# A change to a kernel

A Trainium2 kernel in raw Bass. Each change is traced through the code before it is run; then its result is given, and at the end why.

## The inputs

From the reference program:

~~~python
kernel_name = 'mk_recurrent_d1_jaxref_r8_073b31'
_drawn_inputs = setup_inputs
def setup_inputs(seed: int=0):
    np.random.seed(seed)
    _w = jnp.asarray
    def _L0_attn_setup():
        import jax, jax.numpy as jnp
        import numpy as np
        D_MODEL = 256
        NHEAD = 16
        LN_EPS = 1e-05
        key = jax.random.key(seed)
        ks = jax.random.split(key, 6)
        scale = 1.0 / np.sqrt(D_MODEL)
        return {'x': jax.random.normal(ks[0], (4, 512, D_MODEL), dtype=jnp.float32), 'Wq': jax.random.normal(ks[1], (D_MODEL, D_MODEL), dtype=jnp.float32) * scale, 'Wv': jax.random.normal(ks[2], (D_MODEL, D_MODEL), dtype=jnp.float32) * scale, 'Wg': jax.random.normal(ks[3], (D_MODEL, D_MODEL), dtype=jnp.float32) * scale, 'Wo': jax.random.normal(ks[4], (D_MODEL, D_MODEL), dtype=jnp.float32) * scale, 'beta': jnp.full((NHEAD,), -0.2, dtype=jnp.float32), 'ln_g': jnp.ones((D_MODEL,), dtype=jnp.float32), 'ln_b': jnp.zeros((D_MODEL,), dtype=jnp.float32)}
    _L0_attn_in = _L0_attn_setup()
    def _L0_ffn_setup():
        import jax, jax.numpy as jnp
        import numpy as np
        NUM_EXPERTS = 8
        TOP_K = 2
        key = jax.random.key(seed)
        ks = jax.random.split(key, 5)
        B, L, D, H = (2, 256, 256, 512)
        return {'layer_input': jax.random.normal(ks[0], (B, L, D), jnp.float32), 'router_weight': jax.random.normal(ks[1], (NUM_EXPERTS, D), jnp.float32) * 0.02, 'w_in': jax.random.normal(ks[2], (NUM_EXPERTS, 2 * H, D), jnp.float32) * 0.02, 'w_out': jax.random.normal(ks[3], (NUM_EXPERTS, D, H), jnp.float32) * 0.02, 'bias': jax.random.normal(ks[4], (D,), jnp.float32) * 0.02}
    _L0_ffn_in = _L0_ffn_setup()
    _d = {'L0_attn_x': _L0_attn_in['x'], 'L0_attn_Wq': _L0_attn_in['Wq'], 'L0_attn_Wv': _L0_attn_in['Wv'], 'L0_attn_Wg': _L0_attn_in['Wg'], 'L0_attn_Wo': _L0_attn_in['Wo'], 'L0_attn_beta': _L0_attn_in['beta'], 'L0_attn_ln_g': _L0_attn_in['ln_g'], 'L0_attn_ln_b': _L0_attn_in['ln_b'], 'L0_ffn_router_weight': _L0_ffn_in['router_weight'], 'L0_ffn_w_in': _L0_ffn_in['w_in'], 'L0_ffn_w_out': _L0_ffn_in['w_out'], 'L0_ffn_bias': _L0_ffn_in['bias']}
    _x0 = _d['L0_attn_x']
    _d['L0_attn_x'] = jax.random.normal(jax.random.fold_in(jax.random.key(seed), 1), (8, 512, 256), dtype=_x0.dtype)
    del _x0
    return _d
def setup_inputs(seed=0):
    import zlib
    import numpy as np
    out = dict(_drawn_inputs(seed))
    spreads = {'L0_attn_beta': (-0.20000000298023224, 0.6),
     'L0_attn_ln_g': (1.0, 0.6),
     'L0_attn_ln_b': (0.0, 0.8)}
    factors = {'L0_attn_Wq': 6.976,
     'L0_attn_Wv': 6.883,
     'L0_attn_Wg': 7.312,
     'L0_attn_Wo': 6.877,
     'L0_ffn_router_weight': 8.0,
     'L0_ffn_w_in': 8.0,
     'L0_ffn_w_out': 8.0,
     'L0_ffn_bias': 37.82}
    for name, (base, spread) in spreads.items():
        noise = np.random.default_rng([zlib.crc32(name.encode()), seed]).standard_normal(out[name].shape)
        drawn = base * np.exp(spread * noise) if base else spread * noise
        out[name] = jnp.asarray(drawn.astype(out[name].dtype))
    for name, factor in factors.items():
        out[name] = (out[name] * factor).astype(out[name].dtype)
    return out
~~~

## The kernel

This version passes the check below. Parts that the changes do not touch are left out, as marked.

~~~python
from contextlib import ExitStack
import numpy as np
import concourse.bass as bass
from concourse import mybir
F32, F16, I32 = mybir.dt.float32, mybir.dt.float16, mybir.dt.int32
ALU, ACT, AX = mybir.AluOpType, mybir.ActivationFunctionType, mybir.AxisListType
P = 128
B, S, D = 8, 512, 256
T = B * S
NT = T // P
KD = D // P
TPC = S // P
CH = B
# ... lines 14 to 21 stand in the diff
META = 4
ROW = D + META
EW = KD * 2 * HID + KH * D
EARLY = CH - 2
PIECES = 4
# ... lines 27 to 32 stand in the diff
GROUPS = 2
GT = NT // GROUPS
GC = CH // GROUPS
WSCALE = 16.0
EPS = 1e-5
MASKED = -3.0e38
ROWS_OUT = TOPK * T
NO_ROW = float(ROWS_OUT + 1)
# ... lines 41 to 43 left out
def repeat(eng, peeled, end, stride, body):
    for i in range(0, peeled, stride):
        body(i)
    with eng.Fori(peeled, end - stride + 1, stride) as i:
        body(i)
def build(nc, x, wq, wv, wg, wo, beta, ln_g, ln_b, router, w_exp, bias, out):
    ctx = ExitStack()
    with ctx:
        def sb(name, shape, dt=F32):
            return ctx.enter_context(nc.sbuf_tensor(name, shape, dt))
        def sem(name):
            return ctx.enter_context(nc.semaphore(name))
        slots_dram = nc.dram_tensor("slots_dram", (SLOTS, ROW), F32).ap()
        y_dram = nc.dram_tensor("y_dram", (ROWS_OUT, D), F32).ap()
        w_raw = sb("w_raw", [P, E * EW])
        w_hi = w_raw[:, 0:E * EW // 2].bitcast(F16)
        w_lo = w_raw[:, E * EW // 2:E * EW].bitcast(F16)
        xst = w_raw[:, E * EW - NT * D:E * EW].rearrange("p (t d) -> p t d", d=D)
        rows_raw = sb("rows_raw", [P, NT * ROW])
# ... lines 63 to 66 left out
        WORK = 5 * KD * S + STAGES * PIECE
        work = sb("work", [P, WORK])
        at = [0]
        def part(raw, words):
            at[0] += words
            return raw[:, at[0] - words:at[0]]
        def recurrence_buffers(raw):
            n = KD * S
            return (part(raw, n).rearrange("p (m n) -> p m n", m=KD),
                    part(raw, n).rearrange("p (m n) -> p m n", m=KD),
                    part(raw, n // 2).bitcast(F16).rearrange("p (m n) -> p m n", m=KD),
                    part(raw, n // 2).bitcast(F16).rearrange("p (m n) -> p m n", m=KD))
        z = part(work, KD * S).rearrange("p (j d) -> p j d", d=D)
        gate = part(work, KD * S).rearrange("p (m n) -> p m n", m=KD)
        x_early = work[:, at[0]:WORK].rearrange("p (t d) -> p t d", d=D)
        early_buffers = recurrence_buffers(work)
        wst = part(work, STAGES * PIECE).rearrange("p (s n) -> p s n", s=STAGES)
# ... lines 84 to 102 stand in the diff
                for _ in range(CH)]
        x_late = part(w_raw, (CH - X_EARLY) * TPC * D).rearrange("p (t d) -> p t d", d=D)
        late_buffers = recurrence_buffers(w_raw)
        assert at[0] <= E * EW
        res = [a[:, :, 0, :] for a in y_in]
        def x_of(c):
            return (x_early[:, c * TPC:(c + 1) * TPC, :] if c < X_EARLY else
                    x_late[:, (c - X_EARLY) * TPC:(c - X_EARLY + 1) * TPC, :])
        at[0] = (E - 3) * EW // 2
# ... lines 112 to 123 left out
        blk_s, blk_row_f, blk_e8 = [routing((BLOCKS,), "b") for _ in range(3)]
        tok_row = routing((NT,), "t")
        blk_of = routing((BLOCKS,), "b")
        top, least, pos = [[routing((NT,), "t") for c in range(TOPK)] for _ in range(3)]
        th = routing((NT,), "t")
        not_before = routing((P,), "k", dt=F16, words=P // 2)
        ones16 = routing((P,), "k", dt=F16, words=P // 2)
        n_blk_i = routing((E,), "e", dt=I32)
        n_e, n_blk, blk_end, region, base = [routing((E,), "e") for _ in range(5)]
# ... lines 133 to 139 stand in the diff
        cols = sb("cols", [P, 4, KD])
        neg_half = sb("neg_half", [P, TPC])
        spare = sb("spare", [P, 7])
# ... lines 143 to 152 stand in the diff
        AB = [bankA, bankB]
# ... lines 154 to 161 stand in the diff
        rt_loaded, wat_loaded, cols_loaded, bias_loaded = map(
            sem, ("rt_loaded", "wat_loaded", "cols_loaded", "bias_loaded"))
        wst_loaded = [sem(f"wst_loaded{i}") for i in range(STAGES)]
        consts, pool_step = sem("consts"), sem("pool_step")
        rt_hi, rt_split = sem("rt_hi"), sem("rt_split")
        lam_th, lam_ready, bias_halved = sem("lam_th"), sem("lam_ready"), sem("bias_halved")
        wat_hi_ready, wat_lo_ready = sem("wat_hi_ready"), sem("wat_lo_ready")
        bn_done, x_var, x_rstd, x_norm = map(sem, ("bn_done", "x_var", "x_rstd", "x_norm"))
        xt_ps, xt_hi_ready, xt_lo_ready = map(sem, ("xt_ps", "xt_hi_ready", "xt_lo_ready"))
        logits_done, route_step, chosen_ready, ranks_done = map(
            sem, ("logits_done", "route_step", "chosen_ready", "ranks_done"))
        tops_ready, th_ready, routed = map(sem, ("tops_ready", "th_ready", "routed"))
        blocks_ready, rows_scattered, pads_filled = map(
            sem, ("blocks_ready", "rows_scattered", "pads_filled"))
        v_ps, q_ps, g_ps, yt_ps, zt_ps, o_ps = map(
            sem, ("v_ps", "q_ps", "g_ps", "yt_ps", "zt_ps", "o_ps"))
        states_ready, prod_ready, ybn_done, y_var, y_rstd, z_ready = map(
            sem, ("states_ready", "prod_ready", "ybn_done", "y_var", "y_rstd", "z_ready"))
        w_ready, gate_ready, p_ready, p_hi_ready, p_lo_ready, s_ready = map(
# ... lines 181 to 193 stand in the diff
        stored = sem("stored")
        x_v = x.rearrange("(t p) d -> p t d", p=P)
        out_v = out.rearrange("(t p) d -> p t d", p=P)
        y_v = y_dram.rearrange("(t p c) d -> p t c d", p=P, c=TOPK)
        slots_v = slots_dram.rearrange("(n p) r -> p n r", p=P)
        w_exp_v = w_exp.rearrange("p (n w) -> p n w", w=PIECE)
        block = ctx.enter_context(nc.Block())
        @block.sync
        def _(sp):
            def load_x(g):
                for i in range(2):
                    if not isinstance(g, int) or g >= 2:
                        sp.wait_ge(x_loaded[i], g * 8)
                    sp.dma_start(xst[:, bass.ds(g * TPC + i * TPC, TPC), :],
                                 x_v[:, bass.ds(g * TPC + i * TPC, TPC), :]).then_inc(x_loaded[i], 16)
            repeat(sp, 2, CH, 2, load_x)
            def load_w(c):
                for i in range(PIECES):
                    if not isinstance(c, int) or c * PIECES + i >= STAGES:
                        sp.wait_ge(w_lo_ready, c * PIECES + (i + 1 - STAGES))
                    sp.dma_start(wst[:, i % STAGES, :], w_exp_v[:, bass.ds(c * PIECES + i, 1), :].rearrange(
                        "p a w -> p (a w)")).then_inc(wst_loaded[i % STAGES], 16)
# ... lines 216 to 252 stand in the diff
                if c < X_POOL:
                    sp.wait_ge(pool_added, c + 1)
                else:
                    sp.wait_ge(dve_added, c + 1 - X_POOL)
                sp.dma_start(out_v[:, c * TPC:(c + 1) * TPC, :], res[c]).then_inc(stored, 16)
            sp.wait_ge(stored, 16 * CH)
        @block.gpsimd
        def _(pool):
            n = [0]
            def step(ins):
                n[0] += 1
                ins.then_inc(pool_step, 1)
                pool.wait_ge(pool_step, n[0])
# ... lines 266 to 278 left out
            def rstd(i, var_ready, count, out_ready):
# ... lines 280 to 283 left out
                pool.tensor_tensor(stat[i][:, 2, :], stat[i][:, 2, :], stat[i][:, 1, :],
                                   ALU.mult).then_inc(out_ready, 1)
# ... lines 286 to 303 left out
            def scatter(first, end):
                for a in range(first, end):
                    slot, row = scatters[a]
                    if a % (TOPK * GT) == 0:
                        pool.wait_ge(routed, a // (TOPK * GT) + 1)
                    pool.indirect_dma_start(
                        out=slots_dram, out_offset=bass.IndirectOffsetOnAxis(slot, 0),
                        in_=row, in_offset=None,
                        bounds_check=SLOTS - 1, oob_is_err=False).then_inc(rows_scattered, 16)
            done = SCATTERS_FIRST
            scatter(0, done)
            for c in range(EARLY):
                if c >= 1:
                    pool.wait_ge(z_ready, c)
                rstd(0, y_var, c + 1, y_rstd)
                end = min(done + SCATTERS_EACH, N_SCATTERS)
# ... lines 320 to 366 stand in the diff
                pool.tensor_tensor(res[c], res[c], x_of(c), ALU.add).then_inc(pool_added, 1)
            def sum_y(c):
                pool.wait_ge(y_loaded[c], 16)
                pool.tensor_tensor(res[c], y_in[c][:, :, 0, :], y_in[c][:, :, 1, :], ALU.add)\
                    .then_inc(pool_sum, 1)
            for c in range(EARLY, CH):
                pool.wait_ge(z_ready, c)
                rstd(0, y_var, c + 1, y_rstd)
                if c == EARLY:
# ... lines 376 to 380 left out
        def _(act):
            act.dma_start(rt_st[:, :, :], router).then_inc(rt_loaded, 16)
# ... lines 383 to 390 left out
            act.activation(rt[:, :, 0, :], rt_st[:, :, :], ACT.Copy, scale=WSCALE).then_inc(rt_hi, 1)
            def norm_x(g):
                i = g % AHEAD
                act.wait_ge(x_rstd, g + 1)
                for j in range(g * TPC, (g + 1) * TPC):
                    last = act.activation(rows[:, j, 0:D], xst[:, j, :], ACT.Identity,
                                          bias=stat[i][:, 2, j % TPC:j % TPC + 1],
                                          scale=stat[i][:, 1, j % TPC:j % TPC + 1])
                last.then_inc(x_norm, 1)
            def high_xt(g, i):
                act.wait_ge(xt_ps, g + 1)
                act.activation(xnT[:, g, 0:KD, :], AB[i][:, :, :], ACT.Copy).then_inc(xt_hi_ready, 1)
            def route_gates(g):
                tiles = slice(g * GT, (g + 1) * GT)
                act.wait_ge(tops_ready, g + 1)
                act.activation(th[:, tiles], th[:, tiles], ACT.Tanh, scale=0.5 / WSCALE).then_inc(th_ready, 1)
            norm_x(0)
            act.wait_ge(cols_loaded, 48)
            act.activation(cols[:, 3, :], cols[:, 0, :], ACT.Tanh, scale=0.5).then_inc(lam_th, 1)
# ... lines 410 to 420 left out
            def affine(c, buffers=early_buffers):
                _, w, _, _ = buffers
                act.wait_ge(zt_ps, c)
                if not isinstance(c, int) or c >= 2:
                    act.wait_ge(p_lo_ready, KD * (c - 1))
                for m in range(KD):
                    act.activation(w[:, m, :], bankD[:, m, :], ACT.Identity, bias=cols[:, 2, m:m + 1],
                                   scale=cols[:, 1, m:m + 1]).then_inc(w_ready, 1)
            def split_p(c, buffers=early_buffers):
                _, w, p_hi, _ = buffers
                if not isinstance(c, int) or c >= 2:
                    act.wait_ge(o_ps, c - 1)
                for m in range(KD):
                    act.wait_ge(p_ready, KD * (c - 1) + m + 1)
                    act.activation(p_hi[:, m, :], w[:, m, :], ACT.Copy).then_inc(p_hi_ready, 1)
            def convert_w(c, i):
                act.wait_ge(wst_loaded[i % STAGES], c * (PIECES // STAGES * 16) + (i // STAGES * 16 + 16))
                act.activation(w_hi[:, bass.ds((c * PIECES + i) * PIECE, PIECE)], wst[:, i % STAGES, :],
                               ACT.Copy, scale=WSCALE).then_inc(w_hi_ready, 1)
            def keep_s(c):
                act.wait_ge(o_ps, c)
                act.activation(s_all[:, bass.ds(c * TPC - TPC, TPC), :].rearrange("p t d -> p (t d)"),
                               bankC[:, :, :].rearrange("p a b -> p (a b)"), ACT.Copy,
                               scale=1.0 / WSCALE).then_inc(s_ready, 1)
            def silu_moe(*chunks):
                for c in chunks:
# ... lines 447 to 450 left out
                    act.activation(res[c], res[c], ACT.Silu).then_inc(moe_silu, 1)
            def recur(c, convert=True, between=(), buffers=early_buffers, last_early=False):
# ... lines 453 to 459 left out
                act.activation(gate, bankC[:, :, :], ACT.Silu, scale=1.0 / WSCALE).then_inc(gate_ready, 1)
# ... lines 461 to 469 left out
                for j in range(TPC):
                    last = act.activation(z[:, j, :], bankD[:, j // 2, j % 2 * D:j % 2 * D + D],
                                          ACT.Identity, bias=stat[0][:, 2, j:j + 1],
                                          scale=stat[0][:, 1, j:j + 1])
                last.then_inc(z_ready, 1)
                if later:
                    keep_s(c)
            def high_slots(b, i, first):
                act.wait_ge(slot_t_ps, b + 1)
# ... lines 479 to 509 stand in the diff
            split_p(CH, late_buffers)
            silu_moe(*range(len(SUMS_POOL) + 1, CH))
        @block.vector
        def _(dve):
            n = [0]
            def step(ins):
# ... lines 516 to 532 left out
            def low_xt(g, i):
                dve.wait_ge(xt_hi_ready, g + 1)
                dve.tensor_tensor(xnT[:, g, KD:2 * KD, :], AB[i][:, :, :], xnT[:, g, 0:KD, :],
                                  ALU.subtract).then_inc(xt_lo_ready, 1)
# ... lines 537 to 539 left out
            dve.scalar_tensor_tensor(rt[:, :, 1, :], rt_st[:, :, :], WSCALE, rt[:, :, 0, :],
                                     ALU.mult, ALU.subtract).then_inc(rt_split, 1)
# ... lines 542 to 546 left out
            def choose(g):
                tiles = slice(g * GT, (g + 1) * GT)
# ... lines 549 to 563 left out
                dve.tensor_tensor(chosen[:, g, :, :].rearrange("p e t -> p t e"), oh[0][:, tiles, :],
                                  oh[1][:, tiles, :], ALU.add).then_inc(chosen_ready, 1)
# ... lines 566 to 574 left out
            def place(g):
                tiles = slice(g * GT, (g + 1) * GT)
# ... lines 577 to 589 left out
                dve.tensor_scalar(rows[:, tiles, D + 2], th[:, tiles], -0.5 / WSCALE, 0.5 / WSCALE,
                                  ALU.mult, ALU.add).then_inc(routed, 1)
                if g == 0:
                    step(dve.tensor_tensor(base[:, :], region[:, :], run[:, 0, :, GT - 1], ALU.add))
            for g in range(CH):
# ... lines 595 to 597 left out
                if g == GC:
                    choose(0)
                    dve.wait_ge(wat_hi_ready, 1)
                    dve.scalar_tensor_tensor(wat_lo[:, :, :, :], wat_st, WSCALE, wat_hi[:, :, :, :],
                                             ALU.mult, ALU.subtract).then_inc(wat_lo_ready, 1)
# ... lines 603 to 614 left out
            def list_blocks():
                by_block = [P, BLOCKS, E]
                step(dve.tensor_tensor(blk_le[:, :, :], blk_end[:, :].unsqueeze(1).to_broadcast(by_block),
                                       blk_of[:, :].unsqueeze(2).to_broadcast(by_block), ALU.is_le))
                dve.tensor_tensor(blk_n[:, :, :], blk_le[:, :, :],
                                  n_blk[:, :].unsqueeze(1).to_broadcast(by_block), ALU.mult)
                step(dve.tensor_reduce(blk_e8[:, :], blk_le[:, :, :], AX.X, ALU.add))
                step(dve.tensor_reduce(blk_s[:, :], blk_n[:, :, :], AX.X, ALU.add))
# ... lines 623 to 634 stand in the diff
                states, _, _, _ = buffers
                later = not isinstance(c, int) or c >= 1
                dve.wait_ge(v_ps, c + 1)
                if later:
                    dve.wait_ge(yt_ps, c)
                for m in range(KD):
                    last = dve.tensor_tensor_scan(states[:, m, :], cols[:, 3, m:m + 1].to_broadcast([P, S]),
                                                  bankA[:, m, :], 0.0, ALU.mult, ALU.add)
# ... lines 643 to 648 left out
                dve.scalar_tensor_tensor(states, bankB[:, :, :], 1.0 / WSCALE ** 2, states,
                                         ALU.mult, ALU.mult).then_inc(prod_ready, 1)
# ... lines 651 to 671 left out
                for i in range(PIECES if convert else 0):
                    dve.wait_ge(w_hi_ready, c * PIECES + (i + 1))
                    piece = bass.ds((c * PIECES + i) * PIECE, PIECE)
                    dve.scalar_tensor_tensor(w_lo[:, piece], wst[:, i % STAGES, :], WSCALE, w_hi[:, piece],
                                             ALU.mult, ALU.subtract).then_inc(w_lo_ready, 1)
            def times_gate(c, buffers):
                _, w, p_hi, p_lo = buffers
                for m in range(KD):
# ... lines 680 to 682 left out
                    dve.tensor_tensor(w[:, m, :], w[:, m, :], gate[:, m, :], ALU.mult).then_inc(p_ready, 1)
                for m in range(KD):
                    dve.wait_ge(p_hi_ready, KD * (c - 1) + m + 1)
                    dve.tensor_tensor(p_lo[:, m, :], w[:, m, :], p_hi[:, m, :], ALU.subtract)\
                       .then_inc(p_lo_ready, 1)
            repeat(dve, 2, EARLY, 1, recur)
            dve.wait_ge(rows_scattered, 16 * N_SCATTERS)
            def low_slots(b, i):
# ... lines 691 to 731 stand in the diff
                   .then_inc(moe_sum, 1)
            def finish(c):
                dve.wait_ge(moe_silu, c + 1)
                if c < CH - 1:
                    dve.wait_ge(s_ready, c + 1)
                    dve.tensor_tensor(res[c], res[c], s_all[:, c * TPC:(c + 1) * TPC, :], ALU.mult)\
# ... lines 738 to 743 left out
            def add_x(c):
                dve.wait_ge(gated, c + 1)
                dve.wait_ge(x_early_loaded, 16 * X_EARLY)
                dve.wait_ge(x_late_loaded, 16)
                dve.tensor_tensor(res[c], res[c], x_of(c), ALU.add).then_inc(dve_added, 1)
# ... lines 749 to 764 left out
        def _(pe):
            def three(out_ap, pairs, hi_l, lo_l, hi_r, lo_r):
                todo = [(a(k), b(k)) for k in pairs for a, b in ((hi_l, hi_r), (hi_l, lo_r), (lo_l, hi_r))]
                for n, (lhsT, rhs) in enumerate(todo):
                    last = pe.matmul(out_ap, lhsT, rhs, start=(n == 0), stop=(n == len(todo) - 1))
                return last
# ... lines 771 to 816 left out
            project_half(bankC, 2, 0, 1).then_inc(g_ps, 1)
            for g in range(CH - 3, CH):
                route_x(g).then_inc(logits_done, 1)
            def transpose_z(c, after_blocks=False):
                pe.wait_ge(z_ready, c)
                if after_blocks:
                    pe.wait_ge(slot_lo_ready, BLOCKS)
# ... lines 824 to 828 left out
            def project_out(c, buffers):
                _, _, p_hi, p_lo = buffers
                pe.wait_ge(p_lo_ready, KD * c)
# ... lines 832 to 838 left out
            def recur(c, after_blocks=False, buffers=early_buffers, last=False):
                states, _, _, _ = buffers
# ... lines 841 to 843 left out
                project(bankB, 0, c).then_inc(q_ps, 1)
# ... lines 845 to 848 left out
                if later:
                    project(bankC, 2, c).then_inc(g_ps, 1)
# ... lines 851 to 862 left out
                    pe.wait_ge(gate_ready, c + 1)
                    project_out(c, buffers)
            project(bankA, 1, 0).then_inc(v_ps, 1)
            count_ranks(1)
            repeat(pe, 1, EARLY - 1, 1, recur)
# ... lines 868 to 928 stand in the diff
                recur(c, c == EARLY, late_buffers, c == CH - 1)
            transpose_z(CH)
            project_out(CH, late_buffers)
_OUT_SHAPE = (B, S, D)
def kernel(L0_attn_x, L0_attn_Wq, L0_attn_Wv, L0_attn_Wg, L0_attn_Wo, L0_attn_beta, L0_attn_ln_g,
# ... lines 934 to 961 left out
~~~

## The check

Each version is built for the chip and then run in the instruction-level simulator with its race detector on. The run must end, and the outputs must be finite and agree with the reference within bounds. A version can fail by a data race, a semaphore race, a deadlock, NaN or inf, wrong values, a read of memory that it has not written, or a refusal by the build. The simulator fills memory that was never written with NaN and refuses most reads of bytes that still belong to an earlier tile.

## Change 1, to the kernel above

~~~diff
--- before.py
+++ after.py
@@ -14,8 +14,7 @@
 NH = 16
 E, HID, TOPK = 8, 512, 2
 KH = HID // P
-BLOCK = 256
-SB = BLOCK // P
+BLOCK = P
 BLOCKS = (TOPK * T + E * (BLOCK - 1)) // BLOCK
 REGION = T + BLOCK
 SLOTS = E * REGION + BLOCK
@@ -27,6 +26,8 @@
 PIECE = E * EW // (EARLY * PIECES)
 STAGES = 4
 X_EARLY = 7
+DEEP = 4
+PAIRS = BLOCKS // 2
 AHEAD = 4
 X_POOL = 6
 SUMS_POOL = (1, 2, 3, 4)
@@ -84,19 +85,19 @@
         assert at[0] == WORK and X_EARLY * TPC * D == WORK - 2 * KD * S
         wat_st = work[:, 0:4 * KD * D].rearrange("p (a k d) -> p a k d", a=4, k=KD)
         at[0] = 0
-        slot_in = [part(rows_raw, SB * ROW).rearrange("p (s r) -> p s r", r=ROW) for _ in range(2)]
+        slot_in = part(rows_raw, DEEP * ROW).rearrange("p (s r) -> p s r", r=ROW)
         xT = [part(rows_raw, KD * BLOCK).bitcast(F16).rearrange("p (q n) -> p q n", q=2 * KD)
               for _ in range(2)]
-        sil = [part(rows_raw, 2 * BLOCK).rearrange("p (m n) -> p m n", m=2) for _ in range(2)]
-        g32 = [part(rows_raw, 2 * BLOCK).rearrange("p (m n) -> p m n", m=2) for _ in range(2)]
+        sil = [part(rows_raw, KH * BLOCK).rearrange("p (m n) -> p m n", m=KH) for _ in range(2)]
+        g32 = [part(rows_raw, KH * BLOCK).rearrange("p (m n) -> p m n", m=KH) for _ in range(2)]
         g_hi = [part(rows_raw, KH * BLOCK // 2).bitcast(F16).rearrange("p (m n) -> p m n", m=KH)
                 for _ in range(2)]
         g_lo = [part(rows_raw, KH * BLOCK // 2).bitcast(F16).rearrange("p (m n) -> p m n", m=KH)
                 for _ in range(2)]
-        ys = [part(rows_raw, SB * D).rearrange("p (s d) -> p s d", d=D) for _ in range(2)]
+        ys = part(rows_raw, DEEP * D).rearrange("p (s d) -> p s d", d=D)
         half_bias = part(rows_raw, D)
-        is_first, gate_c, dest_f = [[part(rows_raw, SB) for _ in range(2)] for _ in range(3)]
-        dest = [part(rows_raw, SB).bitcast(I32) for _ in range(2)]
+        is_first, gate_c, dest_f = [[part(rows_raw, 2) for _ in range(2)] for _ in range(3)]
+        dest = [part(rows_raw, 2).bitcast(I32) for _ in range(2)]
         assert at[0] <= NT * ROW
         at[0] = 0
         y_in = [part(w_raw, TPC * TOPK * D).rearrange("p (t c d) -> p t c d", t=TPC, c=TOPK)
@@ -133,7 +134,7 @@
         assert at[0] <= E * EW // 2
         wat_hi = sb("wat_hi", [P, 4, KD, D], F16)
         wat_lo = sb("wat_lo", [P, 4, KD, D], F16)
-        rt_st = sb("rt_st", [P, KD, E])
+        rt_st = work[:, 4 * KD * D:4 * KD * D + KD * E].rearrange("p (k e) -> p k e", k=KD)
         rt = sb("rt", [P, KD, 2, E], F16)
         ident32 = sb("ident32", [P, P])
         fill32 = sb("fill32", [P, ROW])
@@ -143,10 +144,9 @@
         bn = [sb(f"bn{i}", [P, TPC, 6]) for i in range(AHEAD)]
         mv = [sb(f"mv{i}", [P, TPC, 2]) for i in range(AHEAD)]
         stat = [sb(f"stat{i}", [P, 3, TPC]) for i in range(AHEAD)]
-        pad_row = sb("pad_row", [1, E], I32)
         blk_e = sb("blk_e", [P, BLOCKS])
-        blk_off = sb("blk_off", [1, BLOCKS], I32)
-        blk_row = sb("blk_row", [1, BLOCKS], I32)
+        blk_table = sb("blk_table", [65, BLOCKS], I32)
+        blk_off, blk_row, pad_row = blk_table[0:1, :], blk_table[32:33, :], blk_table[64:65, 0:E]
         pos_i = [sb(f"pos_i{c}", [P, NT], I32) for c in range(TOPK)]
         bankA, bankB, bankC, bankD = [
             ctx.enter_context(nc.psum_tensor(f"bank{n}", [P, 2, 512], F32)) for n in "ABCD"]
@@ -154,8 +154,8 @@
         logits_ps = bankD[:, 0, 0:NT * E].rearrange("p (t e) -> p t e", t=NT)
         rank_ps = bankD[:, 1, 0:E * NT].rearrange("p (g e t) -> p g e t", g=GROUPS, e=E)
         total_ps = bankD[:, 1, E * NT:2 * E * NT].rearrange("p (g e t) -> p g e t", g=GROUPS, e=E)
-        slots_ps = [bankD[:, i, :].rearrange("p (k n) -> p k n", k=KD) for i in range(2)]
-        first_slots_ps = bankB[:, 0, :].rearrange("p (k n) -> p k n", k=KD)
+        slots_ps = [bankD[:, i, 0:KD * BLOCK].rearrange("p (k n) -> p k n", k=KD) for i in range(2)]
+        first_slots_ps = bankB[:, 0, 0:KD * BLOCK].rearrange("p (k n) -> p k n", k=KD)
         def slots_ps_of(b, i):
             return first_slots_ps if isinstance(b, int) and b == 0 else slots_ps[i]
         x_loaded = [sem(f"x_loaded{i}") for i in range(2)]
@@ -181,13 +181,13 @@
             sem, ("w_ready", "gate_ready", "p_ready", "p_hi_ready", "p_lo_ready", "s_ready"))
         w_hi_ready, w_lo_ready = sem("w_hi_ready"), sem("w_lo_ready")
         x_early_loaded, x_late_loaded = sem("x_early_loaded"), sem("x_late_loaded")
-        slot_loaded = [sem(f"slot_loaded{i}") for i in range(2)]
+        slot_loaded = [sem(f"slot_loaded{i}") for i in range(DEEP)]
         slot_t_ps, slot_hi_ready, slot_lo_ready, h_ps, y_ps, y_sb = map(
             sem, ("slot_t_ps", "slot_hi_ready", "slot_lo_ready", "h_ps", "y_ps", "y_sb"))
         sil_ready, g_ready, g_hi_ready, g_split = map(
             sem, ("sil_ready", "g_ready", "g_hi_ready", "g_split"))
         meta_ready = sem("meta_ready")
-        y_scattered = [sem(f"y_scattered{i}") for i in range(2)]
+        y_scattered = [sem(f"y_scattered{i}") for i in range(DEEP)]
         y_loaded = [sem(f"y_loaded{c}") for c in range(CH)]
         pool_sum, moe_sum, moe_silu, gated, pool_added, dve_added = map(
             sem, ("pool_sum", "moe_sum", "moe_silu", "gated", "pool_added", "dve_added"))
@@ -216,37 +216,44 @@
             for c in range(3):
                 load_w(c)
             sp.wait_ge(blocks_ready, 1)
-            no_tokens = fill32[:, :].unsqueeze(1).to_broadcast([P, SB, ROW])
-            sp.dma_start(slots_v[:, E * REGION // P:, :], no_tokens).then_inc(pads_filled, 16)
+            sp.dma_start(slots_v[:, E * REGION // P, :], fill32[:, :]).then_inc(pads_filled, 16)
             for e in range(E):
                 row = sp.value_load(pad_row[0:1, e:e + 1], min_val=0, max_val=SLOTS - BLOCK)
-                sp.dma_start(slots_dram[bass.ds(row, BLOCK), :].rearrange("(s p) r -> p s r", p=P),
-                             no_tokens).then_inc(pads_filled, 16)
+                sp.dma_start(slots_dram[bass.ds(row, BLOCK), :], fill32[:, :]).then_inc(pads_filled, 16)
             with sp.Fori(3, EARLY) as c:
                 load_w(c)
             sp.wait_ge(pads_filled, 16 * (E + 1))
             sp.wait_ge(rows_scattered, 16 * N_SCATTERS)
-            def load_slots(b, i):
-                if not isinstance(b, int) or b >= 2:
-                    sp.wait_ge(slot_t_ps, b - 1)
-                    sp.wait_ge(meta_ready, b - 1)
+            def load_slots(q, j, again):
+                b, i = q * 2 + j % 2, j
+                if again:
+                    sp.wait_ge(slot_t_ps, b - (DEEP - 1))
+                    if j % 2 == 0:
+                        sp.wait_ge(meta_ready, q - 1)
                 row = sp.value_load(blk_row[0:1, bass.ds(b, 1)], min_val=0, max_val=E * REGION // P)
-                sp.dma_start(slot_in[i], slots_v[:, bass.ds(row, SB), :]).then_inc(slot_loaded[i], 16)
-            def two(b):
-                load_slots(b, 0)
-                load_slots(b + 1, 1)
-                for c in range(b - 2, min(b, X_EARLY)) if isinstance(b, int) and b >= 2 else ():
-                    if c == 0:
-                        sp.wait_ge(w_lo_ready, EARLY * PIECES)
-                        sp.wait_ge(p_lo_ready, KD * (EARLY - 1))
-                    tiles = slice(c * TPC, (c + 1) * TPC)
-                    sp.dma_start(x_early[:, tiles, :], x_v[:, tiles, :]).then_inc(x_early_loaded, 16)
-            repeat(sp, X_EARLY + 3, BLOCKS - 1, 2, two)
-            load_slots(BLOCKS - 1, (BLOCKS - 1) % 2)
+                sp.dma_start(slot_in[:, i, :], slots_v[:, bass.ds(row, 1), :].rearrange(
+                    "p a r -> p (a r)")).then_inc(slot_loaded[i], 16)
+            def load_pair(q, half, again=True):
+                load_slots(q, 2 * half, again)
+                load_slots(q, 2 * half + 1, again)
+            load_pair(0, 0, False)
+            load_pair(1, 1, False)
+            for q in range(2, X_EARLY + 2):
+                load_pair(q, q % 2)
+                c = q - 2
+                if c == 0:
+                    sp.wait_ge(w_lo_ready, EARLY * PIECES)
+                    sp.wait_ge(p_lo_ready, KD * (EARLY - 1))
+                tiles = slice(c * TPC, (c + 1) * TPC)
+                sp.dma_start(x_early[:, tiles, :], x_v[:, tiles, :]).then_inc(x_early_loaded, 16)
+            with sp.Fori(X_EARLY + 2, PAIRS - 1, 2) as q:
+                load_pair(q, 1)
+                load_pair(q + 1, 0)
+            load_slots(PAIRS, 2 * (PAIRS % 2), True)
             sp.wait_ge(y_ps, BLOCKS)
             sp.dma_start(x_late, x_v[:, X_EARLY * TPC:, :]).then_inc(x_late_loaded, 16)
-            sp.wait_ge(y_scattered[0], 16 * SB * ((BLOCKS + 1) // 2))
-            sp.wait_ge(y_scattered[1], 16 * SB * (BLOCKS // 2))
+            for i in range(DEEP):
+                sp.wait_ge(y_scattered[i], 16 * ((BLOCKS - i + DEEP - 1) // DEEP))
             for c in range(CH):
                 sp.dma_start(y_in[c], y_v[:, c * TPC:(c + 1) * TPC, :, :]).then_inc(y_loaded[c], 16)
             for c in range(CH):
@@ -320,47 +327,53 @@
                 scatter(done, end)
                 done = end
             n_meta = n[0]
-            def meta(b, i, first):
-                pool.wait_ge(slot_loaded[i], b * 8 + 16 if i == 0 else b * 8 + 8)
-                if not first:
-                    pool.wait_ge(y_sb, b - 1)
-                    pool.wait_ge(y_scattered[i], b * 16 if i == 0 else b * 16 - 16)
-                e_b = blk_e[:, bass.ds(b, 1)].to_broadcast([P, SB])
-                pool.tensor_tensor(is_first[i][:, :], slot_in[i][:, :, D], e_b, ALU.subtract)\
+            def meta(q, half, again, n_blocks=2):
+                b, w = q * 2, n_blocks
+                slots = slice(2 * half, 2 * half + w)
+                for i in range(2 * half, 2 * half + w):
+                    pool.wait_ge(slot_loaded[i], q * 8 + (16 - 16 * half))
+                if again:
+                    pool.wait_ge(y_sb, b - 2)
+                    for i in range(2 * half, 2 * half + 2):
+                        pool.wait_ge(y_scattered[i], q * 8 - 16 * half + 8 * half)
+                pool.tensor_tensor(is_first[half][:, 0:w], slot_in[:, slots, D], blk_e[:, bass.ds(b, w)],
+                                   ALU.subtract).then_inc(pool_step, 1)
+                pool.wait_ge(pool_step, q * 3 + n_meta + 1)
+                pool.tensor_tensor(spare[:, half:half + 1], spare[:, 6:7], spare[:, 6:7], ALU.add)
+                pool.tensor_scalar(is_first[half][:, 0:w], is_first[half][:, 0:w], 0.0, None, ALU.is_equal)\
                     .then_inc(pool_step, 1)
-                pool.wait_ge(pool_step, b * 3 + n_meta + 1)
-                pool.tensor_tensor(spare[:, i:i + 1], spare[:, 6:7], spare[:, 6:7], ALU.add)
-                pool.tensor_scalar(is_first[i][:, :], is_first[i][:, :], 0.0, None, ALU.is_equal)\
-                    .then_inc(pool_step, 1)
-                pool.wait_ge(pool_step, b * 3 + n_meta + 2)
-                pool.tensor_tensor(gate_c[i][:, :], slot_in[i][:, :, D + 1], is_first[i][:, :], ALU.mult)
-                pool.tensor_tensor(dest_f[i][:, :], slot_in[i][:, :, D + 3], is_first[i][:, :], ALU.subtract)\
-                    .then_inc(pool_step, 1)
-                pool.wait_ge(pool_step, b * 3 + n_meta + 3)
-                pool.tensor_tensor(gate_c[i][:, :], gate_c[i][:, :], slot_in[i][:, :, D + 2], ALU.add)
-                pool.tensor_copy(dest[i][:, :], dest_f[i][:, :]).then_inc(meta_ready, 1)
-            def scatter_y(b, i):
-                pool.wait_ge(y_sb, b + 1)
-                pool.wait_ge(meta_ready, b + 1)
-                pool.tensor_tensor(spare[:, 2 + i:3 + i], spare[:, 6:7], spare[:, 6:7], ALU.add)
-                for s in range(SB):
-                    pool.indirect_dma_start(
-                        out=y_dram, out_offset=bass.IndirectOffsetOnAxis(dest[i][:, s:s + 1], 0),
-                        in_=ys[i][:, s, :], in_offset=None,
-                        bounds_check=ROWS_OUT - 1, oob_is_err=False).then_inc(y_scattered[i], 16)
+                pool.wait_ge(pool_step, q * 3 + n_meta + 2)
+                pool.tensor_tensor(gate_c[half][:, 0:w], slot_in[:, slots, D + 1], is_first[half][:, 0:w],
+                                   ALU.mult)
+                pool.tensor_tensor(dest_f[half][:, 0:w], slot_in[:, slots, D + 3], is_first[half][:, 0:w],
+                                   ALU.subtract).then_inc(pool_step, 1)
+                pool.wait_ge(pool_step, q * 3 + n_meta + 3)
+                pool.tensor_tensor(gate_c[half][:, 0:w], gate_c[half][:, 0:w], slot_in[:, slots, D + 2],
+                                   ALU.add)
+                pool.tensor_copy(dest[half][:, 0:w], dest_f[half][:, 0:w]).then_inc(meta_ready, 1)
+            def scatter_y(q, j, half):
+                pool.wait_ge(y_sb, q * 2 + j + 1)
+                pool.wait_ge(meta_ready, q + 1)
+                pool.tensor_tensor(spare[:, 2 + j:3 + j], spare[:, 6:7], spare[:, 6:7], ALU.add)
+                i = 2 * half + j
+                pool.indirect_dma_start(
+                    out=y_dram, out_offset=bass.IndirectOffsetOnAxis(dest[half][:, j:j + 1], 0),
+                    in_=ys[:, i, :], in_offset=None,
+                    bounds_check=ROWS_OUT - 1, oob_is_err=False).then_inc(y_scattered[i], 16)
+            def scatter_pair(q, half, again=True, next_blocks=2):
+                scatter_y(q, 0, half)
+                meta(q + 1, 1 - half, again, next_blocks)
+                scatter_y(q, 1, half)
             pool.wait_ge(rows_scattered, 16 * N_SCATTERS)
-            meta(0, 0, True)
-            meta(1, 1, True)
-            scatter_y(0, 0)
-            with pool.Fori(2, BLOCKS - 2, 2) as b:
-                meta(b, 0, False)
-                scatter_y(b - 1, 1)
-                meta(b + 1, 1, False)
-                scatter_y(b, 0)
-            meta(BLOCKS - 1, 0, False)
-            scatter_y(BLOCKS - 2, 1)
-            scatter_y(BLOCKS - 1, 0)
-            n[0] += 3 * BLOCKS
+            meta(0, 0, False)
+            scatter_pair(0, 0, False)
+            with pool.Fori(1, PAIRS - 3, 2) as q:
+                scatter_pair(q, 1)
+                scatter_pair(q + 1, 0)
+            scatter_pair(PAIRS - 2, 1)
+            scatter_pair(PAIRS - 1, 0, next_blocks=1)
+            scatter_y(PAIRS, 0, PAIRS % 2)
+            n[0] += 3 * (PAIRS + 1)
             pool.wait_ge(x_early_loaded, 16 * X_EARLY)
             def add_x(c):
                 pool.wait_ge(gated, c + 1)
@@ -479,31 +492,29 @@
                 if not first:
                     act.wait_ge(h_ps, b * 2 - 2)
                 act.activation(xT[i][:, 0:KD, :], slots_ps_of(b, i), ACT.Copy).then_inc(slot_hi_ready, 1)
-            def halves(b, i, before, last=False):
-                for j in range(2):
-                    if j == 1 and not last:
-                        high_slots(b + 1, 1 - i, before == 0)
-                    act.wait_ge(h_ps, b * 2 + j + 1)
-                    if before >= 1:
-                        act.wait_ge(g_ready, b * 2 - 1 + j)
-                    act.activation(sil[j], AB[j][:, :, 0:BLOCK], ACT.Silu,
-                                   scale=1.0 / WSCALE).then_inc(sil_ready, 1)
-                    act.wait_ge(g_ready, b * 2 + j + 1)
-                    if before >= 2:
-                        act.wait_ge(y_ps, b - 1)
-                    act.activation(g_hi[i][:, 2 * j:2 * j + 2, :], g32[j], ACT.Copy)\
-                       .then_inc(g_hi_ready, 1)
+            def hidden_act(b, i, before, last=False):
+                act.wait_ge(h_ps, b * 2 + 1)
+                if before >= 2:
+                    act.wait_ge(g_ready, b - 1)
+                act.activation(sil[i], AB[i][:, 0, :].rearrange("p (m n) -> p m n", m=KH), ACT.Silu,
+                               scale=1.0 / WSCALE).then_inc(sil_ready, 1)
+                if not last:
+                    high_slots(b + 1, 1 - i, before == 0)
+                act.wait_ge(g_ready, b + 1)
+                if before >= 2:
+                    act.wait_ge(y_ps, b - 1)
+                act.activation(g_hi[i], g32[i], ACT.Copy).then_inc(g_hi_ready, 1)
             repeat(act, 1, EARLY - 1, 1, recur)
             recur(EARLY - 1, last_early=True)
             act.dma_start(half_bias, bias).then_inc(bias_loaded, 16)
-            halves(0, 0, 0)
+            hidden_act(0, 0, 0)
             act.wait_ge(bias_loaded, 16)
             act.activation(half_bias, half_bias, ACT.Copy, scale=0.5).then_inc(bias_halved, 1)
-            halves(1, 1, 1)
+            hidden_act(1, 1, 1)
             with act.Fori(2, BLOCKS - 2, 2) as b:
-                halves(b, 0, 2)
-                halves(b + 1, 1, 2)
-            halves(BLOCKS - 1, 0, 2, last=True)
+                hidden_act(b, 0, 2)
+                hidden_act(b + 1, 1, 2)
+            hidden_act(BLOCKS - 1, 0, 2, last=True)
             recur(EARLY, False, (0,), late_buffers)
             recur(CH - 1, False, SUMS_POOL, late_buffers)
             affine(CH, late_buffers)
@@ -623,12 +634,11 @@
                 step(dve.tensor_tensor(blk_row_f[:, :], blk_of[:, :], blk_s[:, :], ALU.subtract))
                 step(dve.scalar_tensor_tensor(blk_row_f[:, :], blk_e8[:, :], float(REGION // BLOCK),
                                               blk_row_f[:, :], ALU.mult, ALU.add))
-                dve.tensor_scalar(blk_row[:, :], blk_row_f[0:1, :], float(SB), float(E * REGION // P),
-                                  ALU.mult, ALU.min)
+                dve.tensor_scalar(blk_row, blk_row_f[32:33, :], float(E * REGION // P), None, ALU.min)
                 step(dve.tensor_single_scalar(blk_e8[:, :], blk_e8[:, :], float(E - 1), ALU.min))
-                dve.tensor_single_scalar(blk_off[:, :], blk_e8[0:1, :], float(EW), ALU.mult)
+                dve.tensor_single_scalar(blk_off, blk_e8[0:1, :], float(EW), ALU.mult)
                 dve.tensor_single_scalar(blk_e[:, :], blk_e8[:, :], -16.0, ALU.add)
-                dve.tensor_tensor(pad_row[:, :], region[0:1, :], n_e[0:1, :], ALU.add)\
+                dve.tensor_tensor(pad_row, region[64:65, :], n_e[64:65, :], ALU.add)\
                    .then_inc(blocks_ready, 1)
             dve.wait_ge(lam_ready, 1)
             def recur(c, convert=True, buffers=early_buffers):
@@ -691,41 +701,42 @@
                 dve.wait_ge(slot_hi_ready, b + 1)
                 dve.tensor_tensor(xT[i][:, KD:2 * KD, :], slots_ps_of(b, i), xT[i][:, 0:KD, :],
                                   ALU.subtract).then_inc(slot_lo_ready, 1)
-            def half(b, i, j):
-                dve.wait_ge(sil_ready, b * 2 + j + 1)
-                dve.scalar_tensor_tensor(g32[j], sil[j], 1.0 / WSCALE, AB[j][:, :, BLOCK:2 * BLOCK],
+            def product(b, i):
+                dve.wait_ge(sil_ready, b + 1)
+                dve.wait_ge(h_ps, b * 2 + 2)
+                dve.scalar_tensor_tensor(g32[i], sil[i], 1.0 / WSCALE,
+                                         AB[i][:, 1, :].rearrange("p (m n) -> p m n", m=KH),
                                          ALU.mult, ALU.mult).then_inc(g_ready, 1)
-                dve.wait_ge(g_hi_ready, b * 2 + j + 1)
-                dve.tensor_tensor(g_lo[i][:, 2 * j:2 * j + 2, :], g32[j], g_hi[i][:, 2 * j:2 * j + 2, :],
-                                  ALU.subtract).then_inc(g_split, 1)
-            def gate_y(b, i, first):
+            def product_low(b, i):
+                dve.wait_ge(g_hi_ready, b + 1)
+                dve.tensor_tensor(g_lo[i], g32[i], g_hi[i], ALU.subtract).then_inc(g_split, 1)
+            def gate_y(b, q, j, first):
                 dve.wait_ge(y_ps, b + 1)
-                dve.wait_ge(meta_ready, b + 1)
+                dve.wait_ge(meta_ready, q + 1)
                 if not first:
-                    dve.wait_ge(y_scattered[i], b * 16 if i == 0 else b * 16 - 16)
-                for s in range(SB):
-                    last = dve.scalar_tensor_tensor(ys[i][:, s, :], bankC[:, i, s * D:s * D + D],
-                                                    gate_c[i][:, s:s + 1], half_bias,
-                                                    ALU.mult, ALU.add)
-                last.then_inc(y_sb, 1)
-            def halves(b, i, last=False):
-                half(b, i, 0)
+                    dve.wait_ge(y_scattered[j], b * 4 - 4 * j)
+                half = j // 2
+                dve.scalar_tensor_tensor(ys[:, j, :], bankC[:, b % 2 if isinstance(b, int) else j % 2, 0:D],
+                                         gate_c[half][:, j % 2:j % 2 + 1], half_bias,
+                                         ALU.mult, ALU.add).then_inc(y_sb, 1)
+            def one_block(b, i, before=None, last=False):
                 if not last:
                     low_slots(b + 1, 1 - i)
-                half(b, i, 1)
+                product(b, i)
+                if before is not None:
+                    gate_y(*before)
+                product_low(b, i)
             low_slots(0, 0)
-            halves(0, 0)
-            halves(1, 1)
+            one_block(0, 0)
             dve.wait_ge(bias_halved, 1)
-            gate_y(0, 0, True)
-            with dve.Fori(2, BLOCKS - 2, 2) as b:
-                halves(b, 0)
-                gate_y(b - 1, 1, False)
-                halves(b + 1, 1)
-                gate_y(b, 0, False)
-            halves(BLOCKS - 1, 0, True)
-            gate_y(BLOCKS - 2, 1, False)
-            gate_y(BLOCKS - 1, 0, False)
+            for b in range(1, DEEP + 1):
+                one_block(b, b % 2, (b - 1, (b - 1) // 2, b - 1, True))
+            one_block(DEEP + 1, 1, (DEEP, DEEP // 2, 0, False))
+            with dve.Fori(DEEP // 2 + 1, PAIRS - 1, 2) as q:
+                for j in range(DEEP):
+                    one_block(q * 2 + j, j % 2, (q * 2 + (j - 1), q + (j - 1) // 2, (j + 1) % DEEP, False))
+            one_block(BLOCKS - 1, 0, (BLOCKS - 2, PAIRS - 1, (BLOCKS - 2) % DEEP, False), last=True)
+            gate_y(BLOCKS - 1, PAIRS, (BLOCKS - 1) % DEEP, False)
             def sum_y(c):
                 dve.wait_ge(y_loaded[c], 16)
                 dve.tensor_tensor(res[c], y_in[c][:, :, 0, :], y_in[c][:, :, 1, :], ALU.add)\
@@ -868,61 +879,63 @@
             recur(EARLY - 1, last=True)
             def weights_at(b):
                 return pe.value_load(blk_off[0:1, bass.ds(b, 1)], min_val=0, max_val=(E - 1) * EW)
-            def transpose_slots(b, i, first):
-                pe.wait_ge(slot_loaded[i], b * 8 + 16 if i == 0 else b * 8 + 8)
+            def transpose_slots(b, j, loaded, first):
+                i = j % 2
+                pe.wait_ge(slot_loaded[j], loaded)
                 if not first:
                     pe.wait_ge(slot_lo_ready, b - 1)
                 for k in range(KD):
-                    for s in range(SB):
-                        last = pe.transpose(slots_ps_of(b, i)[:, k, s * P:s * P + P],
-                                            slot_in[i][:, s, k * P:k * P + P], ident32[:, :])
+                    last = pe.transpose(slots_ps_of(b, i)[:, k, :], slot_in[:, j, k * P:k * P + P],
+                                        ident32[:, :])
                 last.then_inc(slot_t_ps, 1)
-            def hidden(b, i, j, off, first):
-                if not first:
-                    pe.wait_ge(g_ready, b * 2 - 1 + j)
-                for m in (2 * j, 2 * j + 1):
-                    for half in range(2):
-                        col = half * HID + m * P
-                        last = three(AB[j][:, m % 2, half * BLOCK:half * BLOCK + BLOCK], range(KD),
-                                     lambda k: w_hi[:, bass.ds(off + (k * 2 * HID + col), P)],
-                                     lambda k: w_lo[:, bass.ds(off + (k * 2 * HID + col), P)],
-                                     lambda k: xT[i][:, k, :],
-                                     lambda k: xT[i][:, KD + k, :])
+            def hidden(i, half, off):
+                for m in range(KH):
+                    col = half * HID + m * P
+                    last = three(AB[i][:, half, m * BLOCK:m * BLOCK + BLOCK], range(KD),
+                                 lambda k: w_hi[:, bass.ds(off + (k * 2 * HID + col), P)],
+                                 lambda k: w_lo[:, bass.ds(off + (k * 2 * HID + col), P)],
+                                 lambda k: xT[i][:, k, :],
+                                 lambda k: xT[i][:, KD + k, :])
                 last.then_inc(h_ps, 1)
             def outputs(b, i, off, first):
-                pe.wait_ge(g_split, b * 2 + 2)
+                pe.wait_ge(g_split, b + 1)
                 if first:
                     pe.wait_ge(s_ready, EARLY - 1)
                 else:
                     pe.wait_ge(y_sb, b - 1)
-                for s in range(SB):
-                    last = three(bankC[:, i, s * D:s * D + D], range(KH),
-                                 lambda k: g_hi[i][:, k, s * P:s * P + P],
-                                 lambda k: g_lo[i][:, k, s * P:s * P + P],
-                                 lambda k: w_hi[:, bass.ds(off + (KD * 2 * HID + k * D), D)],
-                                 lambda k: w_lo[:, bass.ds(off + (KD * 2 * HID + k * D), D)])
-                last.then_inc(y_ps, 1)
-            def one_block(b, i, first=False, last=False, second=False):
+                three(bankC[:, i, 0:D], range(KH),
+                      lambda k: g_hi[i][:, k, :],
+                      lambda k: g_lo[i][:, k, :],
+                      lambda k: w_hi[:, bass.ds(off + (KD * 2 * HID + k * D), D)],
+                      lambda k: w_lo[:, bass.ds(off + (KD * 2 * HID + k * D), D)]).then_inc(y_ps, 1)
+            def one_block(b, i, j, loaded, first=False, last=False, second=False):
                 off = weights_at(b)
                 pe.wait_ge(slot_lo_ready, b + 1)
-                hidden(b, i, 0, off, first)
+                if not first and not second:
+                    pe.wait_ge(g_ready, b - 1)
+                hidden(i, 0, off)
                 if first:
                     pe.wait_ge(z_ready, EARLY)
                 if not last:
-                    transpose_slots(b + 1, 1 - i, first)
-                hidden(b, i, 1, off, first)
+                    transpose_slots(b + 1, j, loaded, first)
+                hidden(i, 1, off)
                 if not first:
-                    outputs(b - 1, 1 - i, weights_at(b - 1), second)
-            transpose_slots(0, 0, True)
+                    outputs(b - 1, 1 - i, weights_at(b - 1), second or (isinstance(b, int) and b == 2))
+            def loaded_of(b):
+                return b // DEEP * 16 + 16
+            transpose_slots(0, 0, 16, True)
             pe.wait_ge(w_lo_ready, EARLY * PIECES)
-            one_block(0, 0, first=True)
-            one_block(1, 1, second=True)
-            with pe.Fori(2, BLOCKS - 2, 2) as b:
-                one_block(b, 0)
-                one_block(b + 1, 1)
-            one_block(BLOCKS - 1, 0, last=True)
+            one_block(0, 0, 1, loaded_of(1), first=True)
+            one_block(1, 1, 2, loaded_of(2), second=True)
+            for b in range(2, DEEP + 2):
+                one_block(b, b % 2, (b + 1) % DEEP, loaded_of(b + 1))
+            with pe.Fori(DEEP + 2, BLOCKS - 4, DEEP) as b:
+                for n in range(DEEP):
+                    j = (DEEP + 2 + n + 1) % DEEP
+                    one_block(b + n, n % 2, j, b * 4 + (4 * (n + 1) - 4 * j + 16))
+            one_block(BLOCKS - 1, 0, 0, 0, last=True)
             outputs(BLOCKS - 1, 0, weights_at(BLOCKS - 1), False)
-            pe.wait_ge(g_ready, 2 * BLOCKS)
+            pe.wait_ge(g_ready, BLOCKS)
             pe.wait_ge(y_sb, BLOCKS)
             project(bankA, 1, EARLY).then_inc(v_ps, 1)
             for c in range(EARLY, CH):
~~~

### Trace

1. The hunks, in order.
- Constants: BLOCK = 128, SB removed, DEEP = 4. BLOCKS = 9208 // 128 = 71, PAIRS = 35, REGION = 4224, SLOTS = 33920.
- `rows_raw` parts: four slots in `slot_in` and `ys`; two full-width `sil`, `g32`, `g_hi`, `g_lo`; two-wide meta tiles.
- `rt_st` becomes a view of `work`. `blk_table` replaces `pad_row`, `blk_off` and `blk_row`.
- `slots_ps` and `first_slots_ps` shrink to 256 columns.
- `slot_loaded` and `y_scattered` become four semaphores each.
- sync: pads, pair loads, x loads, final waits. gpsimd: meta per pair, scatter per block.
- scalar: `hidden_act`. vector: `list_blocks`, `product`, `gate_y`. tensor: `hidden`, `outputs`, loops.

2. Does `rows_raw` hold the parts? 1040 + 512 + 1024 + 1024 + 512 + 512 + 1024 + 256 + 16 = 5920 words, against 32 * 260 = 8320. Separate tiles: before, 64 + 32 + 156 + 156 + 156 = 564 bytes for `rt_st`, `pad_row`, `blk_off`, `blk_row`, `blk_e`. After, 284 + 284 = 568. Growth is 4 bytes before padding. The routing parts grow too, but their full list is left out.

3. Does `rt_st` at work words 2048 to 2063 meet another tile? `wat_st` ends at 2048 and `wst` starts at 5120. The words belong to early `states`, first written by the vector recurrence, later in that queue than the subtraction reading `rt_st`. That subtraction also takes `rt[:, :, 0, :]` from the scalar engine. The wait between them is in left-out lines, so the alias is not closed here.

4. Are partitions 32 and 64 of `blk_table` filled correctly? `blk_row` reads `blk_row_f[32:33]`, and `pad_row` reads `region[64:65]` and `n_e[64:65]`; each instruction keeps one start quadrant. `blk_e` reads `blk_e8`, and `base` reads `region`, on every partition. REGION // BLOCK = 33, and the clamp 264 is the last of 265 rows of `slots_v`. A pad is 128 rows, and a partial block needs at most 127. The block-count rounding lines are left out.

5. Sync loads. q = 0 to 8 are peeled, the loop runs q = 9, 11, ..., 33, and the last call is block 70 in slot 2; 70 % 4 = 2. Reuse waits for `slot_t_ps` at b - 3, the transpose of b - 4, and for `meta_ready` at q - 1, the meta of q - 2. Both readers are covered. The first `x_early` load follows block 5's load, whose wait is `slot_t_ps` >= 2. The tensor queue reaches that after its wait on `z_ready` EARLY, so the early buffers are finished.

6. Tensor counts. Peeled blocks are 0 to 5; the loop runs b = 6, 10, ..., 66 and covers 6 to 69. For b = 6 the next blocks 7, 8, 9, 10 use slots 3, 0, 1, 2, with `loaded` 32, 48, 48, 48. Each equals 16 * (block // 4 + 1). The transposes therefore wait for full completion.

7. PSUM. `hidden(i, half, off)` fills `AB[i][:, half, 0:512]`, exactly one bank, with four groups run one after another. The PSUM page of the Trainium skill says a first matmul clears status bits over its bank, not data, so completed groups keep their sums. Rewriting AB[i] waits `g_ready` >= b - 1, which is product(b - 2). The scalar read of half 0 and the tensor write of half 1 use different banks. `outputs(2)` waits `y_sb` >= 1, so block 0 has left bankC[:, 0].

8. Scalar and vector chain at b = 6. `sil[0]` reuse waits `g_ready` >= 5; `g_hi[0]` reuse waits `y_ps` >= 5; product waits `sil_ready` >= 7 and `h_ps` >= 14. Vector loop q = 3: blocks 6, 7, 8, 9 gate blocks 5, 6, 7, 8 with pairs 2, 3, 3, 4 and slots 1, 2, 3, 0. The `ys` wait for block 5 is 20 - 4 = 16, for block 70 it is 280 - 8 = 272 = 17 * 16. These agree with the earlier uses of each slot.

9. Is there a cycle? gate_y(2q + 2) needs meta(q + 1), which gpsimd issues after scatter_y(q, 0), needing only gate_y(2q). Sync's load of pair q + 1 needs meta(q - 1) and transposes through 2q - 1. outputs(b - 1) needs product_low(b - 1), placed after gate_y(b - 2), which needs outputs(b - 2). Every edge goes back to earlier work. No deadlock follows.

10. Meta's load wait: `pool.wait_ge(slot_loaded[i], q * 8 + (16 - 16 * half))`.
- q = 0, half 0: 16, correct. q = 2, half 0: 32, correct.
- q = 1, half 1: 8 + 0 = 8. Slots 2 and 3 have one load each, `.then_inc(slot_loaded[i], 16)`, so full completion is 16.
- q = 3, half 1: 24, while the second load completes at 32. q = 35: 280, while slot 2's eighteenth load completes at 288.
Every odd pair waits eight short.

11. Does another wait cover it? Before reading `slot_in[:, slots, D]`, `meta(1, 1, False)` has no `again` waits. Its predecessor `scatter_y(0, 0, 0)` waits `y_sb` >= 1 and `meta_ready` >= 1. `y_sb` 1 comes from gate_y(0) in vector one_block(1), after low_slots(2), which needs the transpose of block 2. That transpose waits slot_loaded[2] >= 16, so slot 2 is indirectly landed.

12. The same chain for slot 3: block 3's transpose is in tensor one_block(2). gate_y(0) needs `y_ps` 1 from one_block(1) and does not depend on it. Slot 3 at meta(1) is guarded only by `slot_loaded[3] >= 8`. For later odd pairs of two blocks the same gap holds: scatter_y(q - 1, 0) proves the transpose of block 2q, not of 2q + 1.

13. What does 8 prove? The DMA page of the Trainium skill says only the full 16 means all data landed, and an intermediate value does not tell which bytes have. A 128-partition load runs on 16 engines, each adding 1. The read of slot 3 can therefore overlap its DMA write. If a simulator adds 16 in one step, 8 and 16 are crossed together and the shortfall is harmless.

14. The other gpsimd counts: `y_scattered` waits q * 8 - 8 * half, giving 16 for q = 2 and q = 3, and 272 for q = 35. `pool_step` advances 3 per meta over 36 metas, matching `3 * (PAIRS + 1)`. The loop q = 1, 3, ..., 31 plus the peeled head and tail covers all pairs. Final sync waits are 18, 18, 18 and 17 scatters, the right totals.

15. Weighing: one fault stands. Odd-pair meta reads slot 3 after a partial completion count, first met at meta(1, 1). Slot 2 is covered by a transitive chain; slot 3 is not. Its effect depends on whether the count rises in parts. By the stated rule the read is unordered with the load's write, so the forecast is a data race on `slot_in`; a pass remains possible where the increment is atomic.

Verdict before the run: it fails with a data race (chance of passing: 41 in 100).

### Result

The version failed with a semaphore race.

~~~text
SemaphoreRace: Pool (I-1064) waits for semaphore $161 slot_loaded3 >= 8, which can be met part-way through SP (I-331) (incremented it to 16): on hardware the wait may pass before all of it has landed.
~~~

## Trying a fix

Step 10 found it: Pool's `slot_loaded3 >= 8` is the wait of `meta(1, 1, False)`, and 16 is SP's full count for block 3. Odd pairs need `q * 8 + 8`, so the constant must subtract `8 * half`, for slots 2 and 3 alike.

~~~diff
--- before.py
+++ after.py
@@ -332,5 +332,5 @@
                 slots = slice(2 * half, 2 * half + w)
                 for i in range(2 * half, 2 * half + w):
-                    pool.wait_ge(slot_loaded[i], q * 8 + (16 - 16 * half))
+                    pool.wait_ge(slot_loaded[i], q * 8 + (16 - 8 * half))
                 if again:
                     pool.wait_ge(y_sb, b - 2)
~~~

Even pairs keep 16, 32, 48; odd pairs now wait for 16, 32 and finally 288, slot 2's eighteenth load. Each load is issued after waits on earlier blocks only, so the higher count should close no cycle. No space changes. The remaining risk is a second fault hidden by this early stop, chiefly in the `rt_st` alias or other left-out lines; the printed counts for `y_scattered`, `g_ready` and `y_sb` recount correctly. Chance of passing: 83 in 100.

The patched version passed the check.

The pass confirms that the full counts for slots 2 and 3 clear the semaphore race and that no fault behind it stops the check; the patched version was not run on a chip. The patch cures the fault: it only holds odd-pair `meta` until its own loads have landed, and every part of the change stays. Slots 2 and 3 share the one mended line. The `rt_st` alias raised no failure, though lines that order it are left out.

## Why change 1 failed

The deciding rule is in the message and on the DMA page of the Trainium skill: a load's increment of 16 is made up of parts, and an intermediate count does not tell which bytes have landed. Before the change, `b * 8 + 8` for odd blocks gave 16 at b = 1, a full load.

Slot 2 had the same short wait. It is likely unnamed because `scatter_y(0, 0, 0)` first waits for `y_sb` >= 1, which follows block 2's transpose and its full wait. On a chip, `meta` could read stale fields of slot 3.

The trace in hindsight. The missed step is 15, "the forecast is a data race on `slot_in`". Steps 10 to 12 found the right line, slot and value. Step 13 then made the outcome depend on whether the simulator adds 16 in one step, calling that case harmless, and step 15 kept a pass possible on that ground.

The check lists a semaphore race as its own failure, apart from a data race. Step 13 had already stated that the 16 engines each add 1, so a threshold of 8 under `.then_inc(slot_loaded[i], 16)` can be met by different subsets of those increments. With nothing else ordering slot 3's full count before the read, as step 12 showed, the wait itself is the fault, whether or not the bytes collide in one schedule. That pointed to a semaphore race before the run. The patched version changed this count alone and passed.

To carry over. When waits are renumbered from blocks to pairs, evaluate each DMA wait for both halves and compare it with 16 times the number of that slot's DMAs that must have landed. A wait that falls inside one DMA's increment, with no earlier wait that already orders the full count, is a semaphore race in itself, even if the read it guards often comes late enough.
